# A change to a kernel

A Trainium2 kernel in raw Bass. Each change is traced through the code before it is run; then its result is given, and at the end why.

## The inputs

From the reference program:

~~~python
kernel_name = 'mk_adj_preln_d1_adj_r2_0e4020'
_drawn_inputs = setup_inputs
def setup_inputs(seed: int=0):
    np.random.seed(seed)
    _w = jnp.asarray
    def _rec_inputs():
        import jax
        import jax.numpy as jnp
        _gk = jax.random.key(seed)
        x = -0.000929 + 1 * jax.random.normal(jax.random.fold_in(_gk, 1), (8192, 128), jnp.float32)
        _a = jax.random.bernoulli(jax.random.fold_in(_gk, 2), 0.000976562, (8192, 8192))
        _a = jnp.logical_or(_a, jnp.swapaxes(_a, -1, -2))
        _a = jnp.logical_or(_a, jnp.eye(8192, dtype=bool))
        _af = _a.astype(jnp.float32)
        adj = _af
        return (x, adj)
    x, adj = _rec_inputs()
    def _L0_gnn_setup():
        import jax, jax.numpy as jnp
        import numpy as np
        ALPHA = 0.2
        NEG_INF = -9000000000000000.0
        LN_EPS = 1e-05
        N = 2048
        IN_F = 128
        OUT_F = 128
        HEADS = 4
        HEAD_DIM = OUT_F // HEADS
        EDGE_PROB = 0.02
        key = jax.random.key(seed)
        kx, ka, kw, kav = jax.random.split(key, 4)
        x = jax.random.normal(kx, (N, IN_F), dtype=jnp.float32)
        adj = jax.random.bernoulli(ka, EDGE_PROB, (N, N)).astype(jnp.float32)
        adj = jnp.maximum(adj, jnp.eye(N, dtype=jnp.float32))
        def xavier(k, shape, gain=1.414):
            fan_in, fan_out = (shape[0], shape[1])
            bound = gain * np.sqrt(6.0 / (fan_in + fan_out))
            return jax.random.uniform(k, shape, jnp.float32, -bound, bound)
        W = xavier(kw, (IN_F, OUT_F))
        a = xavier(kav, (2 * HEAD_DIM, 1))
        gamma = jnp.ones((OUT_F,), dtype=jnp.float32)
        beta = jnp.zeros((OUT_F,), dtype=jnp.float32)
        return {'x': x, 'adj': adj, 'W': W, 'a': a, 'gamma': gamma, 'beta': beta}
    _L0_gnn_all = _L0_gnn_setup()
    _L0_gnn_in = {k: v for k, v in _L0_gnn_all.items() if k in ('W', 'a', 'gamma', 'beta')}
    del _L0_gnn_all
    return {'x': x, 'adj': adj, 'L0_gnn_W': _L0_gnn_in['W'], 'L0_gnn_a': _L0_gnn_in['a'], 'L0_gnn_gamma': _L0_gnn_in['gamma'], 'L0_gnn_beta': _L0_gnn_in['beta']}
def setup_inputs(seed=0):
    import zlib
    import numpy as np
    out = dict(_drawn_inputs(seed))
    spreads = {'L0_gnn_gamma': (1.0, 0.2), 'L0_gnn_beta': (0.0, 0.1)}
    factors = {}
    for name, (base, spread) in spreads.items():
        noise = np.random.default_rng([zlib.crc32(name.encode()), seed]).standard_normal(out[name].shape)
        drawn = base * np.exp(spread * noise) if base else spread * noise
        out[name] = jnp.asarray(drawn.astype(out[name].dtype))
    for name, factor in factors.items():
        out[name] = (out[name] * factor).astype(out[name].dtype)
    return out
~~~

## The kernel

This version passes the check below.

~~~python
import math
import concourse.bass as bass
from concourse import mybir
from contextlib import ExitStack
RMAX = bass.bass_isa.ReduceOp.max
def kernel_body(nc, x, adj, W, a, gamma, beta, out):
    fp32 = mybir.dt.float32
    bf16 = mybir.dt.bfloat16
    fp16 = mybir.dt.float16
    ALU = mybir.AluOpType
    ACT = mybir.ActivationFunctionType
    AX = mybir.AxisListType
    P = 128
    N, F = x.shape
    HD = a.shape[0] // 2
    H = W.shape[1] // HD
    HA = HD + 1
    NT = N // P
    EPS = 1e-5
    SLOPE = 0.2
    RANGE = 14.0
    H_LOW, H_HIGH = 2.0 ** -3, 2.0 ** 5
    PG = 8
    PSTEPS = NT // PG
    SG = 16
    SSTEPS = NT // SG
    IB = 4
    BI = IB * P
    BLOCKS = N // BI
    CJ = 2
    LJ = 4
    NBUF = 4
    CPL = LJ // CJ
    CHUNKS = NT // CJ
    LOADS = NT // LJ
    WC = 4 * HA
    SCALE = 10 * math.log(2.0)
    LO = 2048.0
    ZH = H - 1
    ctx = ExitStack()
    with ctx:
        def sb(name, shape, dt):
            return ctx.enter_context(nc.sbuf_tensor(name, shape, dt))
        def sem(name):
            return ctx.enter_context(nc.semaphore(name))
        weights = sb("weights", [P, NT, H, WC], fp16)
        adj_in = sb("adj_in", [P, NBUF, IB, LJ * P], fp32)
        maskA = sb("maskA", [P, 2, CJ, BI], fp16)
        maskB = sb("maskB", [P, 2, H, CJ, BI], fp16)
        below = sb("below", [P, 2, ZH, CJ, BI], bf16)
        s_rows = sb("s_rows", [P, 2, H, BI], fp32)
        hbig = sb("hbig", [P, NT * H * HA], fp32)
        haug = hbig[:, :].rearrange("p (t h c) -> p t h c", h=H, c=HA)
        sd = sb("sd", [P, 2 * H, NT], fp32)
        negd = sb("negd", [P, NT, H], fp32)
        coefU = sb("coefU", [P, NT, H], fp32)
        coefV = sb("coefV", [P, NT, H], fp32)
        expU = sb("expU", [P, NT, H], fp32)
        expV = sb("expV", [P, NT, H], fp32)
        ident = sb("ident", [P, P], fp32)
        ident16 = sb("ident16", [P, P], bf16)
        ones = sb("ones", [P, P], fp32)
        zero16 = sb("zero16", [1, 512], fp16)
        gam = sb("gam", [P, F], fp32)
        bet = sb("bet", [P, F], fp32)
        small = sb("small", [P, 64], fp32)
        hsum = sb("hsum", [P, H * HA], fp32)
        zf = below[:, :, :, :, :].bitcast(fp32).rearrange("p a b c d -> p (a b c d)")
        bf = maskB[:, :, :, :, :].bitcast(fp32).rearrange("p a b c d -> p (a b c d)")
        wf = weights[:, :, :, :].bitcast(fp32).rearrange("p a b c -> p (a b c)")
        xin = wf[:, 0:NT * F].rearrange("p (t f) -> p t f", f=F)
        hn = wf[:, NT * F:2 * NT * F].rearrange("p (t f) -> p t f", f=F)
        place = [0]
        def take(n):
            place[0] += n
            assert place[0] <= zf.shape[1]
            return zf[:, place[0] - n:place[0]]
        hnT = take(2 * PG * P).rearrange("p (s t n) -> p s t n", s=2, n=P)
        Wsb = take(F)
        WT = take(F)
        WA = take(2 * H)
        Asd = take(2 * H)
        stats = take(NT * 6).rearrange("p (t c) -> p t c", c=6)
        mv = take(NT * 2).rearrange("p (t c) -> p t c", c=2)
        rstd = take(NT)
        nmr = take(NT)
        vpe = take(NT)
        epsc = sb("epsc", [P, SG], fp32)[:, :]
        mhalf = sb("mhalf", [P, SG], fp32)[:, :]
        mone = sb("mone", [P, IB * H], fp32)[:, :]
        inv_lo = sb("inv_lo", [P, 1], fp32)[:, :]
        WG = 4
        WSTEPS = NT // WG
        XN = WG * H * HA
        xw = [bf[:, k * XN:(k + 1) * XN].rearrange("p (t h c) -> p t h c", h=H, c=HA) for k in range(2)]
        sd_st = bf[:, 2 * XN:2 * XN + 4 * P].rearrange("p (k n) -> p k n", n=P)
        o = 2 * XN + 4 * P
        yv = bf[:, o:o + 2 * NT * H].rearrange("p (k h t) -> p k h t", h=H, k=2)
        o += 2 * NT * H
        hmax = bf[:, o:o + PSTEPS]
        LN_FLOATS = 6 * IB * F + 8 * IB
        def ln_buffers(region, at):
            def rows(k, n=1):
                return region[:, at + k * IB * F:at + (k + n) * IB * F]
            return {
                "feat": rows(0).rearrange("p (i f) -> p i f", f=F),
                "tree": rows(1).rearrange("p (i f) -> p i f", f=F),
                "sq": rows(2).rearrange("p (i f) -> p i f", f=F),
                "yout": rows(3).rearrange("p (i f) -> p i f", f=F),
                "x_res": rows(4, 2).rearrange("p (s i f) -> p s i f", s=2, f=F),
                "lnst": region[:, at + 6 * IB * F:at + 6 * IB * F + 8 * IB].rearrange("p (k i) -> p k i", i=IB),
            }
        e = 0
        acc_sb = hbig[:, 0:IB * H * WC].rearrange("p (i h c) -> p i h c", h=H, c=WC)
        e += IB * H * WC
        uu = hbig[:, e:e + IB * H * HA].rearrange("p (i h c) -> p i h c", h=H, c=HA)
        e += IB * H * HA
        vv = hbig[:, e:e + IB * H * HA].rearrange("p (i h c) -> p i h c", h=H, c=HA)
        e += IB * H * HA
        ln_fast = ln_buffers(hbig[:, :], e)
        e += LN_FLOATS
        feat, x_res = ln_fast["feat"], ln_fast["x_res"]
        e0 = hbig[:, e:e + IB * H].rearrange("p (i h) -> p i h", h=H)
        e += IB * H
        assert e <= NT * H * HA
        logits = wf[:, 0:N]
        probs = wf[:, N:2 * N]
        cap = adj_in[:, :, :, :].rearrange("p a b c -> p (a b c)")[:, 0:N]
        d_rows = s_rows[:, :, :, :].rearrange("p a b c -> p (a b c)")
        DC = N // 2
        ln_gen = ln_buffers(bf, 0)
        probsT = maskA[:, :, :, :].bitcast(fp32).rearrange("p s u i -> p s (u i)")
        TG = 4
        GROUPS = NT // TG
        neg_max = small[:, 38:39]
        denom = small[:, 39:40]
        inv_denom = small[:, 40:41]
        flag = sb("flag", [P, 1], mybir.dt.int32)
        bank = [ctx.enter_context(nc.psum_tensor(f"bank{i}", [P, 512], fp32)) for i in range(8)]
        ptr = [[bank[0], bank[1]], [bank[6], bank[7]]]
        ph = [bank[2], bank[3]]
        psd = bank[4]
        pmisc = bank[5]
        accA = [bank[i][:, 0:3 * WC].rearrange("p (h c) -> p h c", c=WC) for i in range(IB)]
        accB = [bank[4 + i][:, 0:2 * WC].rearrange("p (i c) -> p i c", c=WC) for i in range(IB // 2)]
        turned = [bank[6 + s][:, :].bitcast(bf16).rearrange("p (u i) -> p u i", i=BI) for s in range(2)]
        def acc(it, h):
            return accA[it][:, h, :] if h < 3 else accB[it // 2][:, it % 2, :]
        sd_dram = nc.dram_tensor("sd_scratch", [2 * H, N], fp32, kind="Internal").ap()
        consts_loaded = sem("consts_loaded")
        a_loaded = sem("a_loaded")
        consts_made = sem("consts_made")
        asd_clear = sem("asd_clear")
        wt_turned = sem("wt_turned")
        wt_copied = sem("wt_copied")
        wa_made = sem("wa_made")
        wa_copied = sem("wa_copied")
        x_loaded = [sem(f"x_loaded{i}") for i in range(SSTEPS)]
        stats_made = sem("stats_made")
        moments_made = sem("moments_made")
        norm_made = sem("norm_made")
        hn_made = sem("hn_made")
        hn_turned = sem("hn_turned")
        hnT_copied = sem("hnT_copied")
        h_made = sem("h_made")
        h_copied = sem("h_copied")
        hmax_made = sem("hmax_made")
        s_turned = sem("s_turned")
        s_copied = sem("s_copied")
        sd_stored = sem("sd_stored")
        col_max = sem("col_max")
        all_max = sem("all_max")
        bias_made = sem("bias_made")
        exps_made = sem("exps_made")
        expU_negated = sem("expU_negated")
        y_made = sem("y_made")
        coefs_made = sem("coefs_made")
        scaled = sem("scaled")
        hi_made = sem("hi_made")
        rest_made = sem("rest_made")
        lo_made = sem("lo_made")
        hsum_made = sem("hsum_made")
        hsum_copied = sem("hsum_copied")
        adj_loaded = [sem(f"adj_loaded{i}") for i in range(NBUF)]
        rows_loaded = [sem(f"rows_loaded{i}") for i in range(2)]
        tile_turned = sem("tile_turned")
        maskA_made = sem("maskA_made")
        below_made = sem("below_made")
        masks_made = sem("masks_made")
        masks_used = sem("masks_used")
        acc_copied = sem("acc_copied")
        acc_read = sem("acc_read")
        pool_step = sem("pool_step")
        dve_step = sem("dve_step")
        flag_made = sem("flag_made")
        gen_adj = sem("gen_adj")
        gen_d = sem("gen_d")
        gen_d_used = sem("gen_d_used")
        gen_logits = sem("gen_logits")
        gen_probs = sem("gen_probs")
        gen_turned = sem("gen_turned")
        gen_copied = sem("gen_copied")
        gen_multiplied = sem("gen_multiplied")
        gen_summed = sem("gen_summed")
        gen_feat = sem("gen_feat")
        y_stored = sem("y_stored")
        block = ctx.enter_context(nc.Block())
        def chain_on(eng, counter):
            count = [0]
            def step(ins):
                count[0] += 1
                ins.then_inc(counter, 1)
                eng.wait_ge(counter, count[0])
            return step
        def fast(eng):
            eng.wait_ge(flag_made, 1)
            return eng.value_load(flag[0:1, 0:1], min_val=0, max_val=1)
        @block.sync
        def _(sp):
            x_v = x.rearrange("(t p) f -> p t f", p=P)
            for g in range(SSTEPS):
                sp.dma_start(xin[:, g * SG:(g + 1) * SG], x_v[:, g * SG:(g + 1) * SG, :]).then_inc(x_loaded[g], 16)
            sp.dma_start(Wsb, W).then_inc(consts_loaded, 16)
            sp.dma_start(gam[:, :], gamma.partition_broadcast(P)).then_inc(consts_loaded, 16)
            sp.dma_start(bet[:, :], beta.partition_broadcast(P)).then_inc(consts_loaded, 16)
            sp.wait_ge(s_copied, 1)
            sp.dma_start(sd_dram.rearrange("(k h) (t p) -> (h t) k p", p=P, k=4), sd_st).then_inc(sd_stored, 16)
            sp.wait_ge(sd_stored, 16)
            adj_v = adj.rearrange("(b i p) j -> b p i j", i=IB, p=P)
            adj_t = adj.rearrange("(t p) j -> t p j", p=P)
            xr_v = x.rearrange("(b i p) f -> b p i f", i=IB, p=P)
            def block_loads(b, half):
                sp.wait_ge(acc_read, b + 1)
                sp.dma_start(s_rows[:, half], sd_dram[0:H, bass.ds(b * BI, BI)].partition_broadcast(P)).then_inc(rows_loaded[half], 16)
                sp.dma_start(x_res[:, half], xr_v[b]).then_inc(rows_loaded[half], 16)
                with sp.Fori(0, LOADS // NBUF) as q:
                    for k in range(NBUF):
                        sp.wait_ge(tile_turned, b * CHUNKS + q * (NBUF * CPL) + (k + 1) * CPL)
                        sp.dma_start(adj_in[:, k], adj_v[b][:, :, bass.ds(q * (NBUF * LJ * P) + k * LJ * P, LJ * P)]).then_inc(adj_loaded[k], 16)
            def general():
                with sp.Fori(0, BLOCKS) as b:
                    sp.wait_ge(acc_read, b + 2)
                    sp.dma_start(ln_gen["x_res"][:, 0], xr_v[b]).then_inc(rows_loaded[0], 16)
                    with sp.Fori(0, IB) as i:
                        sp.wait_ge(gen_feat, (b * IB + i) * H + 1)
                        sp.dma_start(cap, adj_t[b * IB + i]).then_inc(gen_adj, 16)
                        with sp.Fori(0, H) as h:
                            for c in range(2):
                                sp.wait_ge(gen_d_used, ((b * IB + i) * H + h) * 2 + (c + 1))
                                sp.dma_start(d_rows, sd_dram[bass.ds(h + H, 1), c * DC:(c + 1) * DC].partition_broadcast(P)).then_inc(gen_d, 16)
            takes = fast(sp)
            with sp.If(takes > 0):
                sp.wait_ge(hsum_copied, 1)
                with sp.Fori(0, BLOCKS // 2) as bp:
                    for half in range(2):
                        block_loads(bp * 2 + half, half)
            with sp.Else():
                general()
        @block.gpsimd
        def _(pool):
            def chain():
                return chain_on(pool, pool_step)
            nc.gpsimd.memset(Asd, 0.0).then_inc(asd_clear, 1)
            nc.gpsimd.memset(ones[:, :], 1.0)
            nc.gpsimd.memset(zero16[:, :], 0.0)
            nc.gpsimd.memset(mhalf, -0.5)
            nc.gpsimd.memset(mone, -1.0)
            nc.gpsimd.memset(epsc, EPS)
            nc.gpsimd.memset(inv_lo, 1.0 / LO)
            nc.gpsimd.memset(haug[:, :, :, HD:HA], 1.0)
            nc.gpsimd.memset(ident[:, :], 0.0).then_inc(pool_step, 1)
            pool.wait_ge(pool_step, 1)
            nc.gpsimd.affine_select(out=ident[:, :], in_=ident[:, :], compare_op=ALU.not_equal, fill=1.0,
                                    base=0, pattern=[[-1, P]], channel_multiplier=1).then_inc(pool_step, 1)
            pool.wait_ge(pool_step, 2)
            pool.sem_clear(pool_step)
            nc.gpsimd.tensor_copy(ident16[:, :], ident[:, :]).then_inc(consts_made, 1)
            pool.wait_ge(asd_clear, 1)
            a_v = a.rearrange("(k d) o -> k d o", k=2)
            for h in range(H):
                for k in range(2):
                    pool.dma_start(Asd[h * HD:(h + 1) * HD, k * H + h:k * H + h + 1], a_v[k]).then_inc(a_loaded, 16)
            for g in range(SSTEPS):
                ts = slice(g * SG, (g + 1) * SG)
                pool.wait_ge(moments_made, g + 1)
                step = chain()
                step(nc.gpsimd.tensor_tensor(vpe[:, ts], mv[:, ts, 1], epsc, ALU.add))
                step(nc.gpsimd.tensor_tensor(rstd[:, ts], vpe[:, ts], mhalf, ALU.pow))
                step(nc.gpsimd.tensor_tensor(nmr[:, ts], mv[:, ts, 0], rstd[:, ts], ALU.mult))
                pool.sem_clear(pool_step)
                nc.gpsimd.tensor_scalar(nmr[:, ts], nmr[:, ts], -1.0, None, ALU.mult).then_inc(norm_made, 1)
            pool.wait_ge(col_max, 3)
            nc.gpsimd.partition_all_reduce(small[:, 16:16 + 2 * H + 1], small[:, 0:2 * H + 1], P, RMAX).then_inc(all_max, 1)
            pool.wait_ge(consts_loaded, 48)
            pool.sem_inc(acc_read, 2)
            out_v = out.rearrange("(b i p) f -> b p i f", i=IB, p=P)
            def over(ap, n):
                return ap.unsqueeze(len(ap.shape)).broadcast_to(list(ap.shape) + [n])
            def finish(b, half, buf, step):
                feat, tree, sq, yout, lnst = (buf[k] for k in ("feat", "tree", "sq", "yout", "lnst"))
                def tree_sum(src, dst):
                    w = F // 2
                    step(nc.gpsimd.tensor_tensor(tree[:, :, 0:w], src[:, :, 0:w], src[:, :, w:F], ALU.add))
                    while w > 2:
                        w //= 2
                        step(nc.gpsimd.tensor_tensor(tree[:, :, 0:w], tree[:, :, 0:w], tree[:, :, w:2 * w], ALU.add))
                    step(nc.gpsimd.tensor_tensor(dst, tree[:, :, 0], tree[:, :, 1], ALU.add))
                tree_sum(feat, lnst[:, 0])
                step(nc.gpsimd.tensor_scalar(lnst[:, 1], lnst[:, 0], 1.0 / F, None, ALU.mult))
                step(nc.gpsimd.tensor_tensor(feat, feat, over(lnst[:, 1], F), ALU.subtract))
                step(nc.gpsimd.tensor_tensor(sq, feat, feat, ALU.mult))
                tree_sum(sq, lnst[:, 2])
                step(nc.gpsimd.tensor_scalar(lnst[:, 3], lnst[:, 2], 1.0 / F, EPS, ALU.mult, ALU.add))
                step(nc.gpsimd.tensor_tensor(lnst[:, 4], lnst[:, 3], mhalf[:, 0:IB], ALU.pow))
                step(nc.gpsimd.tensor_tensor(feat, feat, over(lnst[:, 4], F), ALU.mult))
                step(nc.gpsimd.tensor_tensor(feat, feat, gam[:, :].unsqueeze(1).broadcast_to([P, IB, F]), ALU.mult))
                step(nc.gpsimd.tensor_tensor(feat, feat, bet[:, :].unsqueeze(1).broadcast_to([P, IB, F]), ALU.add))
                pool.sem_clear(pool_step)
                nc.gpsimd.tensor_tensor(yout, feat, buf["x_res"][:, half], ALU.add).then_inc(acc_read, 1)
                pool.wait_ge(acc_read, b + 3)
                pool.dma_start(out_v[b], yout).then_inc(y_stored, 16)
                pool.wait_ge(y_stored, b * 16 + 16)
            def combine(b, half):
                hs_b = hsum[:, :].rearrange("p (h c) -> p h c", c=HA).unsqueeze(1).broadcast_to([P, IB, H, HA])
                pool.wait_ge(acc_copied, b * 2 + 4)
                cu = over(coefU[:, bass.ds(b * IB, IB), :], HA)
                cv = over(coefV[:, bass.ds(b * IB, IB), :], HA)
                def part(k):
                    return acc_sb[:, :, :, k * HA:(k + 1) * HA]
                step = chain()
                nc.gpsimd.tensor_tensor(uu, part(1), inv_lo.unsqueeze(2).unsqueeze(3).broadcast_to([P, IB, H, HA]), ALU.mult)
                step(nc.gpsimd.tensor_scalar(vv, part(3), 1.0 / LO, None, ALU.mult))
                nc.gpsimd.tensor_tensor(uu, uu, part(0), ALU.add)
                step(nc.gpsimd.tensor_tensor(vv, vv, part(2), ALU.add))
                nc.gpsimd.tensor_tensor(uu, uu, cu, ALU.mult)
                step(nc.gpsimd.tensor_tensor(vv, vv, cv, ALU.mult))
                step(nc.gpsimd.tensor_tensor(uu, uu, vv, ALU.add))
                step(nc.gpsimd.tensor_scalar(e0, uu[:, :, :, HD], 0.0, None, ALU.is_equal))
                step(nc.gpsimd.tensor_tensor(vv, hs_b, over(e0, HA), ALU.mult))
                step(nc.gpsimd.tensor_tensor(uu, uu, vv, ALU.add))
                step(nc.gpsimd.tensor_tensor(e0, uu[:, :, :, HD], mone.rearrange("p (i h) -> p i h", h=H), ALU.pow))
                step(nc.gpsimd.tensor_tensor(feat.rearrange("p i (h c) -> p i h c", c=HD), uu[:, :, :, 0:HD],
                                             over(e0, HD), ALU.mult))
                return step
            takes = fast(pool)
            with pool.If(takes > 0):
                pool.wait_ge(hsum_copied, 1)
                pool.wait_ge(coefs_made, 1)
                with pool.Fori(0, BLOCKS // 2) as bp:
                    for half in range(2):
                        pool.wait_ge(rows_loaded[half], bp * 32 + 32)
                        step = combine(bp * 2 + half, half)
                        finish(bp * 2 + half, half, ln_fast, step)
            with pool.Else():
                with pool.Fori(0, BLOCKS) as b:
                    pool.wait_ge(gen_feat, b * (IB * H) + (IB * H + 1))
                    pool.wait_ge(rows_loaded[0], b * 16 + 16)
                    finish(b, 0, ln_gen, chain())
        @block.vector
        def _(dve):
            dve.sem_inc(lo_made, 2)
            dve.sem_inc(masks_made, 2)
            dve.sem_inc(maskA_made, 1)
            for g in range(SSTEPS):
                dve.wait_ge(x_loaded[g], 16)
                for t in range(g * SG, (g + 1) * SG):
                    last = nc.vector.bn_stats(stats[:, t], xin[:, t])
                last.then_inc(stats_made, 1)
                dve.wait_ge(stats_made, g + 1)
                for t in range(g * SG, (g + 1) * SG):
                    last = nc.vector.bn_aggr(mv[:, t], stats[:, t])
                last.then_inc(moments_made, 1)
            dve.wait_ge(wt_turned, 1)
            nc.vector.tensor_copy(WT, pmisc[:, 0:F]).then_inc(wt_copied, 1)
            dve.wait_ge(wa_made, 1)
            nc.vector.tensor_copy(WA, pmisc[:, F:F + 2 * H]).then_inc(wa_copied, 1)
            def max_h(st):
                dve.wait_ge(h_copied, st + 1)
                nc.vector.tensor_reduce(hmax[:, st:st + 1], haug[:, st * PG:(st + 1) * PG, :, 0:HD], axis=AX.XYZ, op=ALU.max,
                                        apply_absolute_value=True).then_inc(hmax_made, 1)
            LAG = 2
            for st in range(PSTEPS + LAG):
                if st < PSTEPS:
                    dve.wait_ge(hn_turned, st + 1)
                    if st >= 2:
                        dve.wait_ge(h_made, st - 1)
                    for i in range(2):
                        last = nc.vector.tensor_copy(hnT[:, st % 2, 4 * i:4 * i + 4],
                                                     ptr[st % 2][i][:, :].rearrange("p (t n) -> p t n", n=P))
                    last.then_inc(hnT_copied, 1)
                if st >= LAG:
                    max_h(st - LAG)
            dve.wait_ge(h_copied, PSTEPS)
            dve.wait_ge(hmax_made, PSTEPS)
            nc.vector.tensor_reduce(small[:, 0:H], sd[:, H:2 * H, :], axis=AX.X, op=ALU.max).then_inc(col_max, 1)
            nc.vector.tensor_reduce(small[:, H:2 * H], sd[:, H:2 * H, :], axis=AX.X, op=ALU.min, negate=True).then_inc(col_max, 1)
            nc.vector.tensor_reduce(small[:, 2 * H:2 * H + 1], hmax, axis=AX.X, op=ALU.max).then_inc(col_max, 1)
            dve.wait_ge(s_turned, 1)
            nc.vector.tensor_copy(sd_st, pmisc[:, 0:4 * P].rearrange("p (k n) -> p k n", n=P)).then_inc(s_copied, 1)
            nc.vector.tensor_scalar(negd[:, :, :].rearrange("p t h -> p h t"), sd[:, H:2 * H, :], -1.0, None, ALU.mult)
            dve.wait_ge(all_max, 1)
            nc.vector.tensor_scalar(small[:, 56:60], small[:, 16:16 + H], -1.0, SCALE, ALU.mult, ALU.add)
            nc.vector.tensor_scalar(small[:, 60:64], small[:, 16:16 + H], -SLOPE, SCALE, ALU.mult, ALU.add).then_inc(bias_made, 1)
            for h in range(H):
                nc.vector.tensor_scalar(yv[:, 0, h], sd[:, h, :], small[:, 16 + h:17 + h], 0.0, ALU.add, ALU.min)
                last = nc.vector.tensor_scalar(yv[:, 1, h], sd[:, h, :], small[:, 16 + h:17 + h], 0.0, ALU.add, ALU.max)
            last.then_inc(y_made, 1)
            step = chain_on(dve, dve_step)
            nc.vector.tensor_scalar(small[:, 36:37], small[:, 24:25], H_HIGH, None, ALU.is_le)
            nc.vector.tensor_scalar(small[:, 37:38], small[:, 24:25], H_LOW, None, ALU.is_ge)
            step(nc.vector.tensor_tensor(small[:, 32:36], small[:, 16:16 + H], small[:, 16 + H:16 + 2 * H], ALU.add))
            step(nc.vector.tensor_scalar(small[:, 32:36], small[:, 32:36], RANGE, None, ALU.is_le))
            step(nc.vector.tensor_reduce(small[:, 41:42], small[:, 32:38], axis=AX.X, op=ALU.min))
            nc.vector.tensor_copy(flag[:, :], small[:, 41:42]).then_inc(flag_made, 1)
            dve.sem_clear(dve_step)
            def general():
                dve.wait_ge(coefs_made, 1)
                dve.wait_ge(sd_stored, 16)
                dve.sem_inc(gen_d_used, 1)
                dve.sem_inc(gen_feat, 1)
                BIG = 9e15
                with dve.Fori(0, BLOCKS) as b:
                    with dve.Fori(0, IB) as i:
                        t = b * IB + i
                        dve.wait_ge(acc_read, b + 2)
                        dve.wait_ge(gen_adj, t * 16 + 16)
                        step = chain_on(dve, dve_step)
                        step(nc.vector.tensor_scalar(cap, cap, 0.0, 2 * BIG, ALU.is_gt, ALU.mult))
                        step(nc.vector.tensor_scalar(cap, cap, -BIG, None, ALU.add))
                        dve.sem_clear(dve_step)
                        with dve.Fori(0, H) as h:
                            m = t * H + h
                            step = chain_on(dve, dve_step)
                            for c in range(2):
                                part = logits[:, c * DC:(c + 1) * DC]
                                dve.wait_ge(gen_d, m * 32 + (c + 1) * 16)
                                nc.vector.tensor_scalar(part, d_rows, sd[:, bass.ds(h, 1), bass.ds(t, 1)].squeeze(2), None,
                                                        ALU.add).then_inc(gen_d_used, 1)
                                dve.wait_ge(gen_d_used, m * 2 + (c + 2))
                                step(nc.vector.scalar_tensor_tensor(part, part, SLOPE, part, ALU.mult, ALU.max))
                                step(nc.vector.tensor_tensor(part, part, cap[:, c * DC:(c + 1) * DC], ALU.min))
                            nc.vector.tensor_reduce(neg_max, logits, axis=AX.X, op=ALU.max, negate=True).then_inc(gen_logits, 1)
                            dve.sem_clear(dve_step)
                            for g in range(GROUPS):
                                dve.wait_ge(gen_turned, m * GROUPS + (g + 1))
                                if g >= 2:
                                    dve.wait_ge(gen_multiplied, m * GROUPS + (g - 1))
                                nc.vector.tensor_copy(probsT[:, g % 2], bank[6 + g % 2][:, :]).then_inc(gen_copied, 1)
                            dve.wait_ge(gen_summed, m + 1)
                            step = chain_on(dve, dve_step)
                            step(nc.vector.reciprocal(inv_denom, denom))
                            dve.sem_clear(dve_step)
                            nc.vector.tensor_scalar(ln_gen["feat"][:, bass.ds(i, 1), bass.ds(h * HD, HD)].squeeze(1), bank[0][:, 0:HD],
                                                    inv_denom, None, ALU.mult).then_inc(gen_feat, 1)
            takes = fast(dve)
            with dve.If(takes > 0):
                dve.wait_ge(exps_made, 1)
                nc.vector.tensor_scalar(expU[:, :, :], expU[:, :, :], -1.0, None, ALU.mult).then_inc(expU_negated, 1)
                dve.wait_ge(expU_negated, 1)
                with dve.Fori(0, WSTEPS) as g:
                    for k, ex in enumerate((expU, expV)):
                        dve.wait_ge(lo_made, g * 2 + (k + 1))
                        nc.vector.tensor_tensor(xw[k], haug[:, bass.ds(g * WG, WG)],
                                                ex[:, bass.ds(g * WG, WG), :].unsqueeze(3).broadcast_to([P, WG, H, HA]),
                                                ALU.mult).then_inc(scaled, 1)
                    for k in range(2):
                        dve.wait_ge(hi_made, g * 2 + (k + 1))
                        nc.vector.tensor_tensor(xw[k], xw[k], weights[:, bass.ds(g * WG, WG), :, 2 * k * HA:(2 * k + 1) * HA],
                                                ALU.subtract).then_inc(rest_made, 1)
                dve.wait_ge(hsum_made, 1)
                nc.vector.tensor_copy(hsum[:, :], pmisc[:, 0:H * HA]).then_inc(hsum_copied, 1)
                dve.wait_ge(lo_made, 2 * WSTEPS + 2)
                dve.wait_ge(coefs_made, 1)
                dve.wait_ge(sd_stored, 16)
                def masks(c, slot, half, jt):
                    dve.wait_ge(tile_turned, c + (2 * NBUF + 1))
                    dve.wait_ge(masks_used, c + 1)
                    nc.vector.tensor_scalar(maskA[:, slot], turned[slot], 0.0, 1.0, ALU.is_le, ALU.subtract).then_inc(maskA_made, 1)
                    dve.wait_ge(maskA_made, c + 2)
                    for u in range(CJ):
                        nc.vector.scalar_tensor_tensor(maskB[:, slot, 0, u], s_rows[:, half, 0], negd[:, jt + u:jt + u + 1, 0],
                                                       maskA[:, slot, u], ALU.is_lt, ALU.logical_and)
                    dve.wait_ge(below_made, c + 1)
                    nc.vector.tensor_tensor(maskB[:, slot, H - ZH:H].rearrange("p h u i -> p h (u i)"),
                                            below[:, slot].rearrange("p h u i -> p h (u i)"),
                                            maskA[:, slot].rearrange("p u i -> p (u i)").unsqueeze(1).broadcast_to([P, ZH, CJ * BI]),
                                            ALU.logical_and).then_inc(masks_made, 1)
                def flush(b):
                    dve.wait_ge(masks_used, b * CHUNKS + 2)
                    dve.wait_ge(acc_read, b + 1)
                    nc.vector.tensor_copy(acc_sb[:, 2, 0:3], accA[2])
                    nc.vector.tensor_copy(acc_sb[:, 3, 0:3], accA[3])
                    nc.vector.tensor_copy(acc_sb[:, 0:2, 3], accB[0]).then_inc(acc_copied, 1)
                with dve.Fori(0, BLOCKS // 2) as bp:
                    for half in range(2):
                        b = bp * 2 + half
                        dve.wait_ge(rows_loaded[half], bp * 32 + 32)
                        for k in range(CHUNKS):
                            masks(b * CHUNKS + k, k % 2, half, k * CJ)
                            if k == 0:
                                flush(b)
                flush(BLOCKS)
            with dve.Else():
                general()
        @block.scalar
        def _(act):
            LAG = 2
            for st in range(PSTEPS + LAG):
                if st < PSTEPS:
                    act.wait_ge(norm_made, st * PG // SG + 1)
                    for t in range(st * PG, (st + 1) * PG):
                        last = nc.scalar.activation(hn[:, t], xin[:, t], ACT.Relu, bias=nmr[:, t:t + 1], scale=rstd[:, t:t + 1])
                    last.then_inc(hn_made, 1)
                if st >= LAG:
                    t0 = (st - LAG) * PG
                    act.wait_ge(h_made, st - LAG + 1)
                    for i in range(2):
                        nc.scalar.activation(haug[:, t0 + 4 * i:t0 + 4 * i + 4, :, 0:HD],
                                             ph[i][:, :].rearrange("p (t h c) -> p t h c", h=H, c=HD), ACT.Copy)
                    nc.scalar.activation(sd[:, :, t0:t0 + PG], psd[:, 0:PG * 2 * H].rearrange("p (t c) -> p c t", c=2 * H),
                                         ACT.Copy).then_inc(h_copied, 1)
            act.wait_ge(bias_made, 1)
            for h in range(H):
                nc.scalar.activation(expU[:, :, h], sd[:, H + h, :], ACT.Exp, bias=small[:, 56 + h:57 + h])
                last = nc.scalar.activation(expV[:, :, h], sd[:, H + h, :], ACT.Exp, bias=small[:, 60 + h:61 + h], scale=SLOPE)
            last.then_inc(exps_made, 1)
            act.wait_ge(y_made, 1)
            nc.scalar.activation(coefU[:, :, :].rearrange("p t h -> p h t"), yv[:, 0], ACT.Exp, scale=1.0 - SLOPE)
            nc.scalar.activation(coefV[:, :, :].rearrange("p t h -> p h t"), yv[:, 1], ACT.Exp, scale=SLOPE - 1.0).then_inc(coefs_made, 1)
            def general():
                with act.Fori(0, NT * H) as m:
                    act.wait_ge(gen_logits, m + 1)
                    nc.scalar.activation(probs, logits, ACT.Exp, bias=neg_max, accum_out=denom).then_inc(gen_probs, 1)
            takes = fast(act)
            with act.If(takes > 0):
                with act.Fori(0, WSTEPS) as g:
                    for k in range(2):
                        act.wait_ge(scaled, g * 2 + (k + 1))
                        nc.scalar.activation(weights[:, bass.ds(g * WG, WG), :, 2 * k * HA:(2 * k + 1) * HA], xw[k],
                                             ACT.Copy).then_inc(hi_made, 1)
                    for k in range(2):
                        act.wait_ge(rest_made, g * 2 + (k + 1))
                        nc.scalar.activation(weights[:, bass.ds(g * WG, WG), :, (2 * k + 1) * HA:(2 * k + 2) * HA], xw[k],
                                             ACT.Copy, scale=LO).then_inc(lo_made, 1)
                def compare(c, slot, half, jt):
                    act.wait_ge(masks_made, c + 1)
                    for u in range(CJ):
                        for z in range(ZH):
                            h = H - ZH + z
                            last = nc.scalar.activation(below[:, slot, z, u], s_rows[:, half, h], ACT.Relu,
                                                        bias=negd[:, jt + u:jt + u + 1, h], scale=-1.0)
                    last.then_inc(below_made, 1)
                def flush(b):
                    act.wait_ge(masks_used, b * CHUNKS + 2)
                    act.wait_ge(acc_read, b + 1)
                    nc.scalar.activation(acc_sb[:, 0, 0:3], accA[0], ACT.Copy)
                    nc.scalar.activation(acc_sb[:, 1, 0:3], accA[1], ACT.Copy)
                    nc.scalar.activation(acc_sb[:, 2:4, 3], accB[1], ACT.Copy).then_inc(acc_copied, 1)
                act.wait_ge(hsum_copied, 1)
                with act.Fori(0, BLOCKS // 2) as bp:
                    for half in range(2):
                        b = bp * 2 + half
                        act.wait_ge(rows_loaded[half], bp * 32 + 32)
                        for k in range(CHUNKS):
                            compare(b * CHUNKS + k, k % 2, half, k * CJ)
                            if k == 1:
                                flush(b)
                flush(BLOCKS)
            with act.Else():
                general()
        @block.tensor
        def _(pe):
            pe.sem_inc(tile_turned, 2 * NBUF)
            pe.wait_ge(consts_made, 1)
            pe.wait_ge(consts_loaded, 48)
            nc.tensor.transpose(pmisc[:, 0:F], Wsb, ident[:, :]).then_inc(wt_turned, 1)
            pe.wait_ge(wt_copied, 1)
            pe.wait_ge(a_loaded, 16 * 2 * H)
            nc.tensor.matmul(pmisc[:, F:F + 2 * H], WT, Asd, start=True, stop=True).then_inc(wa_made, 1)
            pe.wait_ge(wa_copied, 1)
            def turn_rows(st):
                pe.wait_ge(hn_made, st + 1)
                if st >= 2:
                    pe.wait_ge(hnT_copied, st - 1)
                for t in range(PG):
                    last = nc.tensor.transpose(ptr[st % 2][t // 4][:, (t % 4) * P:(t % 4 + 1) * P], hn[:, st * PG + t], ident[:, :])
                last.then_inc(hn_turned, 1)
            turn_rows(0)
            for st in range(PSTEPS):
                if st + 1 < PSTEPS:
                    turn_rows(st + 1)
                pe.wait_ge(hnT_copied, st + 1)
                if st >= 1:
                    pe.wait_ge(h_copied, st)
                for t in range(PG):
                    nc.tensor.matmul(ph[t // 4][:, (t % 4) * F:(t % 4 + 1) * F], hnT[:, st % 2, t], Wsb, start=True, stop=True)
                    last = nc.tensor.matmul(psd[:, t * 2 * H:(t + 1) * 2 * H], hnT[:, st % 2, t], WA, start=True, stop=True)
                last.then_inc(h_made, 1)
            pe.wait_ge(h_copied, PSTEPS)
            for k in range(4):
                last = nc.tensor.transpose(pmisc[:, k * P:(k + 1) * P], sd[:, 2 * k:2 * k + 2, :].rearrange("p h t -> p (h t)"), ident[:, :])
            last.then_inc(s_turned, 1)
            def general():
                with pe.Fori(0, BLOCKS * IB) as t:
                    with pe.Fori(0, H) as h:
                        m = t * H + h
                        pe.wait_ge(gen_probs, m + 1)
                        def turn_probs(g):
                            if g >= 2:
                                pe.wait_ge(gen_copied, m * GROUPS + (g - 1))
                            for u in range(TG):
                                j = (g * TG + u) * P
                                last = nc.tensor.transpose(bank[6 + g % 2][:, u * P:(u + 1) * P], probs[:, j:j + P], ident[:, :])
                            last.then_inc(gen_turned, 1)
                        turn_probs(0)
                        for g in range(GROUPS):
                            if g + 1 < GROUPS:
                                turn_probs(g + 1)
                            pe.wait_ge(gen_copied, m * GROUPS + (g + 1))
                            for u in range(TG):
                                last = nc.tensor.matmul(bank[0][:, 0:HD], probsT[:, g % 2, u * P:(u + 1) * P],
                                                        haug[:, g * TG + u, bass.ds(h, 1), 0:HD].squeeze(1),
                                                        start=g + u == 0, stop=g * TG + u == NT - 1)
                            last.then_inc(gen_multiplied, 1)
                        pe.drain().then_inc(gen_summed, 1)
            takes = fast(pe)
            with pe.If(takes > 0):
                pe.wait_ge(s_copied, 1)
                for t in range(NT):
                    last = nc.tensor.matmul(pmisc[:, 0:H * HA], ones[:, :], hbig[:, t * H * HA:(t + 1) * H * HA],
                                            start=t == 0, stop=t == NT - 1)
                last.then_inc(hsum_made, 1)
                pe.wait_ge(hsum_copied, 1)
                def turn(slot, k, cc):
                    a16 = adj_in[:, k].bitcast(bf16)
                    for u in range(CJ):
                        for it in range(IB):
                            j0 = 2 * (cc * CJ + u) * P
                            last = nc.tensor.transpose(turned[slot][:, u, it * P:(it + 1) * P],
                                                       a16[:, it, j0 + 1:j0 + 2 * P:2], ident16[:, :])
                    last.then_inc(tile_turned, 1)
                def clear():
                    for i in range(6):
                        last = nc.tensor.matmul(bank[i][:, :], zero16[0:1, 0:P], zero16[0:1, :], start=True, stop=False,
                                                skip_group_check=True)
                    return last
                def products(c, slot, jt):
                    pe.wait_ge(masks_made, c + 3)
                    for u in range(CJ):
                        w = weights[:, jt + u]
                        for it in range(IB):
                            cols = slice(it * P, (it + 1) * P)
                            mA = maskA[:, slot, u, cols]
                            nc.tensor.matmul(accA[it][:, :, 0:2 * HA], mA, w[:, 0:3, 0:2 * HA], start=False, stop=False,
                                             skip_group_check=True)
                            nc.tensor.matmul(accB[it // 2][:, it % 2, 0:2 * HA], mA, w[:, 3, 0:2 * HA], start=False, stop=False,
                                             skip_group_check=True)
                            for h in range(H):
                                last = nc.tensor.matmul(acc(it, h), maskB[:, slot, h, u, cols], w[:, h], start=False, stop=False,
                                                        skip_group_check=True)
                    last.then_inc(masks_used, 1)
                def attend(b, last=False):
                    pe.wait_ge(acc_copied, b * 2 + 2)
                    clear()
                    for k in range(CHUNKS):
                        ahead = k + 2
                        load, part = divmod(ahead, CPL)
                        if not (last and ahead >= CHUNKS):
                            if part == 0:
                                pe.wait_ge(adj_loaded[load % NBUF], b * (16 * LOADS // NBUF) + 16 * (load // NBUF + 1))
                            pe.wait_ge(maskA_made, b * CHUNKS + (k + 2))
                            turn(ahead % 2, load % NBUF, part)
                        products(b * CHUNKS + k, k % 2, k * CJ)
                clear().then_inc(masks_used, 2)
                pe.wait_ge(adj_loaded[0], 16)
                turn(0, 0, 0)
                turn(1, 0, 1)
                with pe.Fori(0, BLOCKS - 1) as b:
                    attend(b)
                attend(BLOCKS - 1, last=True)
            with pe.Else():
                general()
_INS = ["x", "adj", "L0_gnn_W", "L0_gnn_a", "L0_gnn_gamma", "L0_gnn_beta"]
def kernel(**inputs):
    import numpy as _np
    import concourse.bacc as _bacc
    from concourse import mybir as _mybir
    from concourse.bass_utils import run_bass_kernel_spmd as _run
    nc = _bacc.Bacc("TRN2", target_bir_lowering=False, num_devices=1)
    arrays, args = {}, []
    for name in _INS:
        arr = _np.ascontiguousarray(inputs[name])
        arrays[f"in_{name}_dram"] = arr
        args.append(nc.dram_tensor(f"in_{name}_dram", arr.shape, _mybir.dt.from_np(arr.dtype), kind="ExternalInput").ap())
    o = nc.dram_tensor("out_0_dram", arrays["in_x_dram"].shape, _mybir.dt.float32, kind="ExternalOutput").ap()
    kernel_body(nc, *args, o)
    r = _run(nc, [arrays], core_ids=[0])
    return r.results[0]["out_0_dram"]
~~~

## The check

Each version is built for the chip and then run in the instruction-level simulator with its race detector on. The run must end, and the outputs must be finite and agree with the reference within bounds. A version can fail by a data race, a semaphore race, a deadlock, NaN or inf, wrong values, a read of memory that it has not written, or a refusal by the build. The simulator fills memory that was never written with NaN and refuses most reads of bytes that still belong to an earlier tile.

## Change 1, to the kernel above

~~~diff
--- before.py
+++ after.py
@@ -18,7 +18,7 @@
     NT = N // P
     EPS = 1e-5
     SLOPE = 0.2
-    RANGE = 14.0
+    RANGE = -1.0
     H_LOW, H_HIGH = 2.0 ** -3, 2.0 ** 5
     PG = 8
     PSTEPS = NT // PG
@@ -238,6 +238,8 @@
                         sp.wait_ge(tile_turned, b * CHUNKS + q * (NBUF * CPL) + (k + 1) * CPL)
                         sp.dma_start(adj_in[:, k], adj_v[b][:, :, bass.ds(q * (NBUF * LJ * P) + k * LJ * P, LJ * P)]).then_inc(adj_loaded[k], 16)
             def general():
+                sp.wait_ge(coefs_made, 1)
+                sp.wait_ge(flag_made, 1)
                 with sp.Fori(0, BLOCKS) as b:
                     sp.wait_ge(acc_read, b + 2)
                     sp.dma_start(ln_gen["x_res"][:, 0], xr_v[b]).then_inc(rows_loaded[0], 16)
~~~

### Trace

1. Hunk one: `RANGE = 14.0` becomes `-1.0`. It is read once, in the `is_le` on `small[:, 32:36]`, which feeds `flag`. Hunk two: SP's `general()` first waits `coefs_made` >= 1 and `flag_made` >= 1. No shape or buffer changes.

2. Which branch runs? Columns 32:36 hold max(d) + (-min(d)) per head, which is at least 0. So `is_le -1.0` gives 0, the min reduce gives 0, and `flag` is 0. All five engines read the same flag through `fast`, so all take Else. The fast path no longer executes, and the general path must stand alone.

3. Can the new waits hang? ACT increments `coefs_made` on the coefV activation, before its own branch, after `y_made`. DVE increments `flag_made` before its branch. Neither producer needs anything from SP's general code. SP has already stored `sd_dram` and issued all loads. Both waits are satisfied once.

4. What do they protect? N=8192, NT=64, XN=528. In `bf`, `sd_st` is floats 1056..1568, `yv` 1568..2080 and `hmax` 2080..2088. `ln_gen` has rows of 512 floats: `x_res` slot 0 is 2048..2560, over the tail of `yv` and all of `hmax`. ACT's last read of `yv` carries `coefs_made`; `hmax` was read before `col_max` -> `all_max` -> `flag_made`. The DMA of `x_res` is ordered after both.

5. Do the other `ln_gen` pieces hit live data? `sq` 1024..1536 and `yout` 1536..2048 overlap `sd_st` and `yv`. Pool writes them after `gen_feat` >= 17, and DVE waited `coefs_made` and `sd_stored` first. `lnst` ends at 3104 of 4096.

6. Other aliases. `cap` needs 8192 floats and `adj_in` has 4*4*512 = 8192. `d_rows` is 4096 = DC. `logits` and `probs` take 16384 of 16896 floats, over `xin` and `hn`; ACT's reads of `xin` precede `coefs_made`, and ACT had waited for the last `h_made`, issued after PE's reads of `hn`. `probsT` is 2 x 512 floats in unused `maskA`.

7. SP/DVE counters. m=0: `gen_d_used` starts at 1; SP passes for c=0, DVE consumes `gen_d` 16 and brings it to 2; SP passes c=1, DVE waits 32 and reaches 3. m=100: SP waits 201, 202; DVE waits `gen_d` 3216, 3232. m=255: 511, 512 against 8176, 8192. Only one `gen_d` DMA is in flight. `cap` for row t waits `gen_feat` 4t+1, meaning all earlier heads are finished.

8. PE/DVE ring, GROUPS=16. Turning g=2 waits `gen_copied` 16m+1, the copy of group 0. Copying g=2 waits `gen_multiplied` 16m+1. For g=0 of the next head, `gen_summed` has covered groups 14 and 15. For the last head, group 15 is turned into bank 7 after the copy of group 13. No bank is read and written together.

9. Does bank 0 get restarted before DVE reads it? PE's next head needs `gen_probs`, which needs the next `gen_logits`, issued by DVE behind the read of bank 0 on its FIFO queue. The completed sum is signalled by `pe.drain()`, which waits until the engine is idle, as the Trainium skill's PSUM page states for drains. `start=g + u == 0` is true only for the first matmul.

10. Same-engine reads after writes. Each in-place logits step waits on `dve_step`, or `gen_d_used` 2m+c+2 for the first write. The reciprocal is also stepped. `dve_step` is cleared only after DVE's own last wait on it. ACT reads `neg_max` after `gen_logits`.

11. Pool blocks: b=0 waits `gen_feat` 17 and `rows_loaded[0]` 16, b=15 waits 257 and 256; DVE ends at 1+256 = 257. `acc_read` begins at 2 and rises once per `yout`, so SP and DVE waits of b+2 are met and guard `x_res` and `feat`. `y_stored` guards `yout`.

12. Values: s_i + d_j, leaky slope by max, `cap` of +9e15 or -9e15 by min, max subtracted, fp32 exp and sum. The diagonal is set, and with the max subtracted denom >= 1. Masked entries give exp of a huge negative number, 0. The layer norm, gamma, beta and residual are the shared `finish`.

13. Forecast: no fault survives. The riskiest access is the first `x_res` DMA over `yv`, closed by `sp.wait_ge(coefs_made, 1)`. A pass is expected; residual doubt lies in the general path's first execution.

Verdict before the run: it passes the check (chance of passing: 88 in 100).

### Result

The version passed the check.

## Why change 1 passed

A near version failed with a data race:

~~~text
RaceCondition: Single-core race (core 0)
WRITE(maskB) without proper synchronization with prior op READ(maskB) which is Activation instruction #98, but this WRITE is only synchronized with Activation instructions through #88. The current op is SDMA packets on HWDGE queue of SP (qSPDynamicHW) engines 0,1,2,3,4,5,6,7,8,9,10,11,12,13,14,15 (#5 on engine 0).
Prior Instruction I-1944 : ACT Activation out=[dt.float32@coefV_set:[[256, 128], [1, 4], [4, 64]]] in=[dt.float32@maskB_set+1824:[[4096, 128], [1, 256]], 0, -0.8, 0] func=ActivationFunctionType.Exp  update:S[coefs_made]++1
[cut]
~~~

From that version to this one:

~~~diff
--- before.py
+++ after.py
@@ -239,4 +239,6 @@
                         sp.dma_start(adj_in[:, k], adj_v[b][:, :, bass.ds(q * (NBUF * LJ * P) + k * LJ * P, LJ * P)]).then_inc(adj_loaded[k], 16)
             def general():
+                sp.wait_ge(coefs_made, 1)
+                sp.wait_ge(flag_made, 1)
                 with sp.Fori(0, BLOCKS) as b:
                     sp.wait_ge(acc_read, b + 2)
~~~

Forcing `RANGE = -1.0` gives flag 0, so every engine takes its general branch. The tightest place is SP's first DMA into `ln_gen["x_res"][:, 0]`. That buffer lives in `maskB` viewed as fp32, at floats 2048 to 2560. `yv` fills floats 1568 to 2080, and its second half starts at 1824, so the DMA overwrites the last 32 floats that ACT reads for `coefV`. That activation carries `.then_inc(coefs_made, 1)`, and `sp.wait_ge(coefs_made, 1)` now stands in front of the DMA.

The near version lacks that line. Its message names a WRITE of `maskB` by the SP queue and a prior READ by I-1944, which reads `maskB_set+1824` for 256 floats and updates `coefs_made`. SP was synchronized with ACT only through #88, while the read is #98. `fast(sp)` already waits `flag_made`, but DVE raises that flag without waiting for the coefficient activations. The added `sp.wait_ge(flag_made, 1)` therefore repeats an order already held, including the one for `hmax`; the `coefs_made` wait closes the race. The rule, from the message, is that a write needs a synchronized path from another engine's prior read of the same bytes. The `acc_read` wait gives none, since Pool's opening `pool.sem_inc(acc_read, 2)` satisfies it for block 0.

The trace in hindsight. The forecast was right. Step 4 decided it: it placed `x_res` slot 0 at 2048..2560 over the tail of `yv`, and tied ACT's last read to `coefs_made`. The near version's message confirms the 1824 start of the half that ACT reads. Step 3 rightly found that neither added wait can hang. The recounts of steps 7, 8 and 11 agree with the code, among them 511, 512, 8176, 8192 and 257. The pass settles, for the simulator, the residual doubt about the general path's execution; it settles nothing about the chip.

To carry over. When a change forces a branch that reuses setup buffers under another name, compare the offsets of its first DMA with every late setup read, and require a synchronized path from that last read, such as a wait on the semaphore which it increments; a branch flag raised by another engine need not cover it.
